# A change to a kernel

A Trainium2 kernel in raw Bass. Each change is traced through the code before it is run; then its result is given, and at the end why.

## The inputs

The reference program's inputs, by name, type and shape:

~~~text
x: float32 [50000, 256]
src: int32 [25000]
dst: int32 [25000]
edge_weight: float32 [25000]
L0_gnn_W1: float32 [256, 256]
L0_gnn_a_src1: float32 [4, 64]
L0_gnn_a_dst1: float32 [4, 64]
L0_gnn_b1: float32 [256]
L0_gnn_W2: float32 [256, 256]
L0_gnn_a_src2: float32 [4, 64]
L0_gnn_a_dst2: float32 [4, 64]
L0_gnn_b2: float32 [256]
L1_gnn_Wq: float32 [256, 256]
L1_gnn_Wk: float32 [256, 256]
L1_gnn_Wv: float32 [256, 256]
L2_gnn_W: float32 [256, 256]
L2_gnn_b: float32 [256]
L2_gnn_mag_w: float32 [1, 256]
L2_gnn_mag_b: float32 [1]
L2_gnn_attn_w: float32 [1, 512]
L3_gnn_W6: float32 [256, 256]
L3_gnn_b6: float32 [256]
L3_gnn_W7: float32 [256, 256]
L3_gnn_b7: float32 [256]
L3_gnn_Wp: float32 [256, 256]
L3_gnn_bp: float32 [256]
~~~

## The kernel

This version passes the check below. Parts that the changes do not touch are left out, as marked.

~~~python
import concourse.bass as bass
from concourse import mybir
from contextlib import ExitStack
F32 = mybir.dt.float32
I32 = mybir.dt.int32
BF16 = mybir.dt.bfloat16
ALU = mybir.AluOpType
ACT = mybir.ActivationFunctionType
AX = mybir.AxisListType
P = 128
D = 256
KB = D // P
UNROLL = 2
G = 4
CH = 7
GS = 7
SLOTS = 3
PIECES = (slice(0, 4), slice(4, 7))
# ... lines 19 to 22 left out
F2W = 264
# ... lines 24 to 26 left out
RSQRT = {1.0: (0.7311611771583557, -3.7272350788116455, 5.669443130493164, -4.5601983070373535, 2.474468946456909),
         16.0: (1.4623223543167114, -7.454470157623291, 22.677772521972656, -36.48158645629883, 39.59150314331055)}
ROOT = 16.0
def hold(eng, sem, value, passed):
    base = 0
    if type(sem) is Running:
        sem, base = sem.sem, sem.base
    if type(value) is int:
        if value > 0:
            eng.wait_ge(sem, base + value)
    else:
        eng.wait_ge(sem, value + base)
        eng.sem_inc(passed, 1)
# ... lines 40 to 43 left out
    def __init__(self, n, turn, s, unroll=UNROLL):
        self.n, self.turn, self.s, self.unroll = n, turn, s, unroll
    def back(self, lag):
        return At(self.n - lag, self.turn + (self.s - lag) // self.unroll, (self.s - lag) % self.unroll, self.unroll)
# ... lines 48 to 61 left out
    def alive(self, count):
        return type(self.n) is not int or 0 <= self.n < count
# ... lines 64 to 72 left out
    def go(self, ins):
        self.n += 1
        ins.then_inc(self.sem, 1)
        return self.n
    def need(self, n):
        self.eng.wait_ge(self.sem, n)
    def __call__(self, ins):
        self.need(self.go(ins))
def take(steps, count=None):
    while count is None or count > 0:
        if next(steps, "end") == "end":
            return
        if count is not None:
            count -= 1
def rsqrt(nc, link, y, v, a, times=1.0, h=None):
    V = nc.vector
    h = v if h is None else h
    scale, c3, c2, c1, c0 = RSQRT[times]
# ... lines 91 to 112 left out
    V = nc.vector
# ... lines 114 to 132 left out
    V = nc.vector
# ... lines 134 to 145 left out
    V = nc.vector
# ... lines 147 to 157 left out
def gnn_program(nc, x, src, dst, edge_weight, W1, a_src1, a_dst1, b1, W2, a_src2, a_dst2, b2,
# ... lines 159 to 167 left out
    NG = T // G
# ... lines 169 to 191 left out
    with ctx:
        def sb(name, shape, dt=F32, on=ctx):
            return on.enter_context(nc.sbuf_tensor(name, shape, dt))
# ... lines 195 to 202 left out
        wl = sb("wl", [P, KB, F2W])
# ... lines 204 to 214 left out
        rbl = sb("rbl", [P, F2W])
# ... lines 216 to 257 left out
            def sb(self, name, shape, dt=F32):
                return sb(name + self.tag, shape, dt, self.st)
            def ps(self, name, shape, dt=F32):
                return self.st.enter_context(nc.psum_tensor(name + self.tag, shape, dt))
# ... lines 262 to 269 left out
        with Phase() as ph:
            NB = -(-T // P)
# ... lines 272 to 276 left out
            raw = [ph.sb(f"raw{k}", [P, NB, P], I32) for k in range(3)]
# ... lines 278 to 295 left out
            with nc.Block() as block:
# ... lines 297 to 312 left out
                def _(sp):
# ... lines 314 to 322 left out
                    with nc.allow_non_contiguous_dma(reason="one column of 256 elements"):
                        sp.dma_start(wl[:, :, 258:259], mag_w.rearrange("a (k p) -> p k a", p=P)).then_inc(s_in, 16)
# ... lines 325 to 329 left out
                    sp.dma_start(rbl[:, 0:D], bL.partition_broadcast(P)).then_inc(s_in, 16)
                    sp.dma_start(rbl[:, 258:259], mag_b.partition_broadcast(P)).then_inc(s_in, 16)
# ... lines 332 to 365 left out
                def _(pool):
                    nc.gpsimd.memset(raw[0][:, :, :], 0).then_inc(s_pad, 1)
                    nc.gpsimd.memset(raw[1][:, :, :], OOB).then_inc(s_pad, 1)
                    nc.gpsimd.memset(raw[2][:, :, :], -1).then_inc(s_pad, 1)
                    nc.gpsimd.memset(rows[3][:, :, :], 0.0).then_inc(s_pad, 1)
                    nc.gpsimd.memset(w1[:, :, D:F2W], 0.0).then_inc(s_pad, 1)
                    nc.gpsimd.memset(w2[:, :, D:F2W], 0.0).then_inc(s_pad, 1)
                    nc.gpsimd.memset(wl[:, :, 259:F2W], 0.0).then_inc(s_pad, 1)
                    nc.gpsimd.memset(rbl[:, 259:F2W], 0.0).then_inc(s_pad, 1)
                    nc.gpsimd.memset(rb1[:, D:F2W], 0.0).then_inc(s_pad, 1)
                    nc.gpsimd.memset(rb2[:, D:F2W], 0.0).then_inc(s_pad, 1)
# ... lines 377 to 499 left out
        with Phase() as ph:
# ... lines 501 to 506 left out
            zm = ph.sb("zm", [P, G, D])
            g = ph.sb("g", [P, G, D])
            tt = [ph.sb(f"tt{k}", [P, 2, 4, P]) for k in range(3)]
            hr = ph.sb("hr", [P, 3, G, F2W])
            sq = ph.sb("sq", [P, G, D])
# ... lines 512 to 518 left out
            n2, em, th = ph.sb("n2", [P, 2, G]), ph.sb("em", [P, 2, G]), ph.sb("th", [P, G])
            fac, un, unc = ph.sb("fac", [P, 2, G]), ph.sb("un", [P, G]), ph.sb("unc", [P, G])
# ... lines 521 to 528 left out
            tp = [ph.ps(f"tp{k}", [P, 4, P]) for k in range(2)]
            mm = [ph.ps(f"mm{k}", [P, 2, 512]) for k in range(3)]
# ... lines 531 to 563 left out
            with nc.Block() as block:
# ... lines 565 to 718 left out
                def _(act):
                    pa = ph.passed["act"]
                    act.wait_ge(s["pad"], 1)
                    nc.scalar.activation(warm[:, :], warm[:, :], ACT.Exp).then_inc(s["warm"], 1)
                    act.wait_ge(s["warm"], 1)
                    def copy_turned(at, stage, j, k, halves=(0, 1)):
                        hold(act, s[f"mm{stage}_h"], j.n * 2, pa)
                        for q in halves:
                            hold(act, s["tp_h"], turns_before(at, stage) + (q + 1), pa)
                            nc.scalar.activation(tt[k][:, q, :, :], tp[q][:, :, :], ACT.Copy).then_inc(s["t_h"], 1)
                    def first_rows(n):
                        if 0 <= n < U:
# ... lines 731 to 733 left out
                            for r in range(G):
                                relu = nc.scalar.activation(h1[:, r, :], xin[:, n % XS, r, :], ACT.Relu,
                                                            bias=nm[:, (n + 1) % 2, r:r + 1],
                                                            scale=rt[:, (n + 1) % 2, r:r + 1])
                                if r % 2:
                                    relu.then_inc(s["h1_h"], 1)
                    def third_product(d, q):
                        hold(act, s["mmc_h"], d.n * 2 + (q + 1), pa)
                        nc.scalar.activation(hr[:, d.n % 3, 2 * q:2 * q + 2, :], mm[PAIR["c", q]][:, :, 0:F2W],
                                             ACT.Copy).then_inc(s["hr_h"], 1)
                    def unit(at):
# ... lines 745 to 747 left out
                        if z.alive(U):
                            hold(act, s["f1_h"], z.n * 2 + 2, pa)
                            hold(act, s["g"], z.n * 2, pa)
                            nc.scalar.activation(zm[:, :, :], f1o[:, z.n % OS, :, 0:D], ACT.Relu, scale=-1.0)\
                                .then_inc(s["zm"], 1)
# ... lines 753 to 756 left out
                        if z.alive(U):
                            hold(act, s["zm"], z.n + 1, pa)
                            nc.scalar.activation(zm[:, :, :], zm[:, :, :], ACT.Exp, scale=-1.0).then_inc(s["exp"], 1)
# ... lines 760 to 763 left out
                        if c.alive(U):
                            hold(act, s["stats"], at.n + 2, pa)
                            hold(act, h2_out[c.n % OS], 16 * (c.n // OS), pa)
                            for r in range(G):
                                last = nc.scalar.activation(h2[:, c.n % OS, r, :], x1[:, c.slot4, r, :], ACT.Relu,
                                                            bias=nm[:, at.slot, G + r:G + r + 1],
                                                            scale=rt[:, at.slot, G + r:G + r + 1])
                            last.then_inc(s["h2"], 1)
                        if d.alive(U):
# ... lines 773 to 778 left out
                            nc.scalar.activation(em[:, d.slot, :], em[:, d.slot, :], ACT.Exp, scale=-1.0)\
                                .then_inc(s["sq"], 1)
                        if c.alive(U):
                            copy_turned(at, "c", c, 2)
                        if e.alive(U):
# ... lines 784 to 786 left out
                            for r in range(G):
                                last = nc.scalar.activation(ho[:, e.slot, r, 0:258], hr[:, e.n % 3, r, 0:258], ACT.Copy,
                                                            scale=fac[:, e.slot, r:r + 1])
# ... lines 790 to 794 left out
                def _(dve):
# ... lines 796 to 801 left out
                    def alive(n):
                        return 0 <= n < U
# ... lines 804 to 869 left out
                    def unit(n):
# ... lines 871 to 900 left out
                        for q in range(2):
# ... lines 902 to 906 left out
                            if q == 0 and alive(d):
                                hold(dve, s["hr_h"], d * 2 + 2, pv)
                                V.tensor_scalar(em[:, d % 2, :], hr[:, d % 3, :, 258], -87.0, None, ALU.max)\
                                    .then_inc(s["em"], 1)
# ... lines 911 to 949 left out
        class EdgePass(Phase):
            def __init__(self, width, gathers, table, scatters=False):
                self.width, self.gathers, self.out, self.scatters = width, gathers, table, scatters
            def __enter__(self):
# ... lines 954 to 958 left out
                self.rows = self.sb("rows", [P, 2, G, self.width])
                self.got = [self.sb(f"got{k}", [P, 2, G, t.shape[1]]) for k, (t, c) in enumerate(self.gathers)]
                self.put = self.sb("put", [P, 2, G, self.out.shape[1]])
# ... lines 962 to 966 left out
                self.done = {k: self.sem(k) for k in ("msg", "acc", "rows", "used", "put", "start",
# ... lines 968 to 978 left out
            def start_act(self, act):
                act.wait_ge(self.done["start"], 1)
                nc.scalar.activation(self.warm[:, :], self.warm[:, :], ACT.Exp).then_inc(self.done["warm"], 1)
# ... lines 982 to 1038 left out
            def accumulate(self, pe, at, t):
# ... lines 1040 to 1044 left out
                hold(pe, d["rows"], tile - 1, pp)
                acc = self.acc[t % 2][:, 0:self.width]
# ... lines 1047 to 1049 left out
                hold(pe, d["rows"], tile, pp)
                before = self.rows[:, sl, t - 1, :] if t else self.rows[:, 1 - sl, G - 1, :]
                nc.tensor.matmul(acc, self.carry[:, sl, t * P:(t + 1) * P], before, start=False,
                                 stop=True).then_inc(d["acc"], 1)
            def take_rows(self, act, at, t):
                d, pa = self.done, self.passed["act"]
                hold(act, d["acc"], at.n * G + (t + 1), pa)
                nc.scalar.activation(self.rows[:, at.slot, t, :], self.acc[t % 2][:, 0:self.width],
                                     ACT.Copy).then_inc(d["rows"], 1)
        def turn(nc, rows2, bank):
            for k in range(KB):
                last = nc.tensor.transpose(bank[:, k, :], rows2[:, k * P:(k + 1) * P], ident[:, :])
            return last
        def product(acc, lhs, w):
            for k in range(KB):
                last = nc.tensor.matmul(acc, lhs[:, k, :], w[:, k, :], start=(k == 0), stop=(k == KB - 1))
            return last
# ... lines 1067 to 1075 left out
        class SoftPass(Phase):
# ... lines 1077 to 1079 left out
            def __enter__(self):
# ... lines 1081 to 1088 left out
                self.rows = self.sb("rows", [P, 2, GS, self.width])
                self.crow = self.sb("crow", [P, self.width])
                self.got = self.sb("got", [P, SLOTS, GS, self.src[0].shape[1]])
                if self.dst is not None:
                    self.aim = self.sb("aim", [P, SLOTS, GS, self.dst[0].shape[1]])
                self.put = self.sb("put", [P, 2, GS, self.out.shape[1]])
                self.lg = self.sb("lg", [P, GS, self.kinds, H])
                self.top = self.sb("top", [P, GS, H])
                self.wt = self.sb("wt", [P, 2, (self.kinds * GS + 1) * H])
# ... lines 1098 to 1101 left out
                self.back = self.ps("back", [P, GS + 1, H])
# ... lines 1103 to 1106 left out
                self.done = {k: self.sem(k) for k in ("start", "warm", "ch", "top", "turned", "most", "back", "diff", "wt",
# ... lines 1108 to 1126 left out
            def ratio(self, n):
                return self.wt[:, n % 2, self.kinds * GS * self.h:(self.kinds * GS + 1) * self.h]
# ... lines 1129 to 1134 left out
            def start_act(self, act):
                act.wait_ge(self.done["start"], 1)
                nc.scalar.activation(self.warm[:, :], self.warm[:, :], ACT.Exp).then_inc(self.done["warm"], 1)
# ... lines 1138 to 1142 left out
            def gather(self, pool, n, k, bound, free, count):
# ... lines 1144 to 1148 left out
                for t in range(GS):
                    nc.gpsimd.indirect_dma_start(
                        out=buf[:, n % SLOTS, t, :], out_offset=None, in_=table,
                        in_offset=bass.IndirectOffsetOnAxis(ap=index[:, n * GS + t, col:col + 1], axis=0),
                        bounds_check=bound[k], oob_is_err=False).then_inc(arrived[n % SLOTS].sem, 16)
# ... lines 1154 to 1227 left out
            def differences(self, dve, n):
# ... lines 1229 to 1233 left out
                V.tensor_scalar(self.ratio(n), self.back[:, GS, :], 0.0, None, ALU.min).then_inc(self.done["diff"], 1)
            def exponents(self, act, n):
                hold(act, self.done["diff"], n + 1, None)
                nc.scalar.activation(self.wt[:, n % 2, :], self.wt[:, n % 2, :], ACT.Exp).then_inc(self.done["wt"], 1)
            def carried(self, dve, n, steps=iter(())):
                hold(dve, self.done["wt"], n + 1, None)
                hold(dve, self.done["rows"], n * GS, None)
                hold(dve, self.done["acc"], (n - 1) * GS + 1, None)
                if n == 0:
                    dve.wait_ge(self.done["start"], 1)
                V, H, before = nc.vector, self.h, self.rows[:, 1 - n % 2, GS - 1, :]
                c = D // H
                V.tensor_tensor(self.crow[:, 0:D].rearrange("p (h c) -> p h c", h=H),
                                before[:, 0:D].rearrange("p (h c) -> p h c", h=H),
                                self.ratio(n).unsqueeze(2).to_broadcast([P, H, c]), ALU.mult)
                take(steps, 1)
                V.tensor_tensor(self.crow[:, D:D + H], before[:, D:D + H], self.ratio(n), ALU.mult)\
                    .then_inc(self.done["crow"], 1)
# ... lines 1252 to 1268 left out
            def accumulate(self, pe, n, t):
# ... lines 1270 to 1274 left out
                hold(pe, d["rows"], tile - 1, None)
                acc = self.acc[tile % 2][:, 0:w]
# ... lines 1277 to 1279 left out
                hold(pe, d["rows"], tile, None)
                nc.tensor.matmul(acc, self.carry[:, s, t * P:(t + 1) * P],
                                 self.rows[:, s, t - 1, :] if t else self.crow[:, :], start=False, stop=True)\
                    .then_inc(d["acc"], 1)
# ... lines 1284 to 1287 left out
                hold(act, d["acc"], tile + 1, None)
# ... lines 1289 to 1323 left out
        def within(n):
            return 0 <= n < NS
# ... lines 1326 to 1330 left out
        with SoftPass(HQ, 2, D + HQ, (F1, 0), (F1, 1), F2) as ph:
# ... lines 1332 to 1336 left out
            zm = ph.sb("zm", [P, GS, D])
            den = ph.sb("den", [P, GS, HQ])
            gt = ph.sb("gt", [P, 2, KB, P])
            tp = ph.ps("tp", [P, KB, P])
            mm = ph.ps("mm", [P, 512])
# ... lines 1342 to 1428 left out
            with nc.Block() as block:
                @block.gpsimd
                def _(pool):
# ... lines 1432 to 1434 left out
                    def group(n):
                        if within(n):
                            ph.gather(pool, n, 0, bound, d["acc"], (n - 2) * GS)
# ... lines 1438 to 1460 left out
                def _(dve):
# ... lines 1462 to 1475 left out
                    def group(n):
                        a, b, x, c = n, n - 1, n - 2, n - 3
# ... lines 1478 to 1490 stand in the diff
                                    ph.make_way(dve)
                            last.then_inc(d["g"], 1)
                            ph.make_way(dve)
                        if within(b):
                            hold(dve, d["tp"], (b - 2) * GS, None)
                            for k in PIECES:
                                last = V.tensor_tensor(by_head(o[:, b % SLOTS, k, :], HQ),
                                                       by_head(ph.aim[:, b % SLOTS, k, 0:D], HQ),
                                                       per_head(ph.w_own(b)[:, k, :], D // HQ), ALU.mult)
                                if k is PIECES[0]:
# ... lines 1501 to 1506 left out
                        if within(x):
                            hold(dve, d["crow"], x + 1 if x == NS - 1 else x + 2, None)
                            hold(dve, d["own"], x + 1, None)
                            ph.gat_output(dve, link, x, o[:, x % SLOTS, :, :], den[:, :, :]).then_inc(d["x"], 1)
# ... lines 1511 to 1518 left out
                def _(pe):
                    turn_for_totals(pe)
                    def group(n):
# ... lines 1522 to 1524 left out
                        for t in range(GS + 2):
# ... lines 1526 to 1534 left out
                            if within(c) and 1 <= t <= GS:
# ... lines 1536 to 1539 left out
                                turn(nc, o[:, c % SLOTS, t - 1, :], tp).then_inc(d["tp"], 1)
                            if within(c) and t >= 2:
# ... lines 1542 to 1544 left out
                                nc.tensor.matmul(mm[:, 0:F2W], gt[:, m % 2, 0, :], w2[:, 0, :], start=True, stop=False)
                                nc.tensor.matmul(mm[:, 0:D], ones3[:, :], b2_parts[:, :], start=False, stop=False)
                                nc.tensor.matmul(mm[:, 0:F2W], gt[:, m % 2, 1, :], w2[:, 1, :], start=False, stop=True)\
                                    .then_inc(d["mm"], 1)
                    every(3, group)
                @block.scalar
                def _(act):
                    ph.start_act(act)
                    def group(n):
# ... lines 1554 to 1556 left out
                        for t in range(GS + 2):
                            if within(b) and t < GS:
                                ph.take_rows(act, b, t)
                            if within(c) and 1 <= t <= GS:
                                m = c * GS + (t - 1)
                                hold(act, d["tp"], m + 1, None)
                                hold(act, d["mm"], m - 1, None)
                                nc.scalar.activation(gt[:, m % 2, :, :], tp[:, :, :], ACT.Copy).then_inc(d["gt"], 1)
                            if within(c) and t >= 2:
                                m = c * GS + (t - 2)
                                hold(act, d["mm"], m + 1, None)
                                nc.scalar.activation(ph.put[:, c % 2, t - 2, :], mm[:, 0:F2W], ACT.Copy)\
                                    .then_inc(d["put"], 1)
                                if t == GS + 1:
# ... lines 1571 to 1590 stand in the diff
                    "carry_turned", "filled", "filled_turned")
            d = ph.done
# ... lines 1593 to 1601 left out
            tp = [ph.ps(f"tp{k}", [P, KB, P]) for k in range(2)]
# ... lines 1603 to 1608 left out
            fours = [(ph.acc[0], 0), (ph.acc[1], 0), (ph.turned, 0), (ph.turned, 512)]
# ... lines 1610 to 1661 left out
            with nc.Block() as block:
                @block.gpsimd
                def _(pool):
                    ph.start_pool(pool)
                    bound = [pool.to_reg(N + EP - 1)]
                    def group(n):
                        if within(n):
                            ph.gather(pool, n, 0, bound, d["acc"], (n - 2) * GS)
# ... lines 1670 to 1696 left out
                def _(dve):
# ... lines 1698 to 1708 left out
                    def group(n):
# ... lines 1710 to 1723 left out
                        if within(x):
                            s = x % 2
                            row = x1[:, s, :, :]
                            hold(dve, d["crow"], x + 1 if x == NS - 1 else x + 2, None)
# ... lines 1728 to 1734 left out
                        if within(x):
                            link.need(given)
                            for k in PIECES:
# ... lines 1738 to 1746 left out
                def _(pe):
                    turn_for_fill(pe)
                    def turned_row(e, t):
                        if within(e) and t < GS:
# ... lines 1751 to 1753 left out
                            turn(nc, ph.put[:, e % 2, t, :], tp[m % 2]).then_inc(d["tp"], 1)
                    def query(e, t):
                        if within(e) and t < GS:
# ... lines 1757 to 1759 left out
                            product(qm[:, :], gt[:, m % 2, :, :], wq).then_inc(d["qm"], 1)
# ... lines 1761 to 1776 left out
                def _(act):
                    ph.start_act(act)
                    def take_turned(e, t):
                        if within(e) and t < GS:
                            m = e * GS + t
                            hold(act, d["tp"], m + 1, None)
                            hold(act, d["qm"], m - 1, None)
                            nc.scalar.activation(gt[:, m % 2, :, :], tp[m % 2][:, :, :], ACT.Copy).then_inc(d["gt"], 1)
                    def take_query(e, t):
                        if within(e) and t < GS:
                            m = e * GS + t
                            hold(act, d["qm"], m + 1, None)
                            nc.scalar.activation(qo[:, e % 2, t, :], qm[:, :], ACT.Copy).then_inc(d["q"], 1)
                    def rectified(c, t):
                        if within(c):
                            if t == 0:
                                hold(act, d["stats"], c + 1, None)
                                ph.free_put(act, c)
                                hold(act, d["tp"], (c - 1) * GS, None)
                            nc.scalar.activation(ph.put[:, c % 2, t, :], x1[:, c % 2, t, :], ACT.Relu,
                                                 bias=nm[:, c % 2, t:t + 1], scale=rt[:, c % 2, t:t + 1])\
# ... lines 1798 to 1818 left out
        with EdgePass(D + NH, [(H2, 7), (Q2, 8)], HL) as ph:
            ph.step("tp", "ht", "kvm", "kv", "score", "exp", "x2", "stats", "h", "tp3", "h3", "mm", "raw",
                    "hr", "sq", "xl")
            d = ph.done
            xe = ph.sb("xe", [P, 2, G, D])
            ht = ph.sb("ht", [P, 2, KB, P])
# ... lines 1825 to 1827 left out
            o = ph.sb("o", [P, G, D])
            x2 = ph.sb("x2", [P, 2, G, D])
# ... lines 1830 to 1846 stand in the diff
                @block.gpsimd
                def _(pool):
# ... lines 1849 to 1851 left out
                    def group(at):
                        ph.gather(pool, at, 0, bound, d["tp"], at.n * G - G)
# ... lines 1854 to 1883 left out
                def _(pe):
                    pp = ph.passed["pe"]
                    def group(at):
                        b, c, e, f = at.back(1), at.back(2), at.back(4), at.back(5)
                        if at.alive(NG):
                            ph.gathered(pe, at, 0, pp)
                        for t in range(G):
                            if at.alive(NG):
                                hold(pe, d["ht"], at.n * G + (t - 1), pp)
                                turn(nc, ph.got[0][:, at.slot, t, :], tp[t % 2]).then_inc(d["tp"], 1)
                            p, q = (at, t - 1) if t else (b, G - 1)
                            if p.alive(NG):
                                m = p.n * G + q
                                hold(pe, d["ht"], m + 1, pp)
                                hold(pe, d["kv"], m - 1, pp)
                                product(kv[q % 2][:, :], ht[:, q % 2, :, :], wkv).then_inc(d["kvm"], 1)
                            if e.alive(NG):
                                hold(pe, d["h"], e.n * G + (t + 1), pp)
                                hold(pe, d["h3"], e.n * G + t, pp)
                                turn(nc, h[:, e.slot, t, :], tp3).then_inc(d["tp3"], 1)
                            if c.alive(NG):
                                ph.accumulate(pe, c, t)
                            p, q = (e, t - 1) if t else (f, G - 1)
# ... lines 1907 to 1914 stand in the diff
                    link = Chain(dve, d["ch"])
                    pv = ph.passed["dve"]
# ... lines 1917 to 1922 stand in the diff
                            link.need(n)
                            yield from layernorm_stats(nc, link, st, mean[:, :], dm[:, :], var[:, 0:G])
                        if y.alive(NG):
                            hold(dve, d["sq"], y.n * G + G, pv)
                            link.need(scored[0])
                            V.tensor_scalar(fac[:, :], em[:, y.slot, :], 1.0, None, ALU.add)
# ... lines 1929 to 1931 left out
                            ready = link.go(V.reciprocal(fac[:, :], fac[:, :]))
# ... lines 1933 to 1937 left out
                        if y.alive(NG):
                            link.need(ready)
                            n = link.go(V.scalar_tensor_tensor(fac[:, :], fac[:, :], 1.5 / ROOT, rsq[:, G:2 * G],
                                                               ALU.mult, ALU.mult))
# ... lines 1942 to 1949 stand in the diff
                            rows = ph.rows[:, v.slot, :, :]
                            nd = link.go(V.tensor_scalar(den[:, :, :], rows[:, :, D:D + NH], 1e-9, None, ALU.add))
# ... lines 1952 to 1961 left out
                            dve.sem_inc(d["xl"], 1)
                            for t in range(G):
# ... lines 1964 to 1969 stand in the diff
                            n = link.go(V.tensor_tensor(pr[:, :, :], kvs[:, b.slot, :, 0:D], ph.got[1][:, b.slot, :, :],
                                                        ALU.mult))
# ... lines 1972 to 1977 left out
                                                        ALU.mult, ALU.min))
                            take(steps, 1)
# ... lines 1980 to 2007 stand in the diff
                                            per_head(sc[:, :, :], D // NH), ALU.mult)
                            V.tensor_copy(ph.msg[:, b.slot, :, D:D + NH], sc[:, :, :]).then_inc(d["msg"], 1)
# ... lines 2010 to 2016 left out
                def _(act):
                    pa = ph.passed["act"]
                    ph.start_act(act)
                    def rectified(v, r):
                        if v.alive(NG):
# ... lines 2022 to 2024 left out
                            nc.scalar.activation(h[:, v.slot, r, :], x2[:, v.slot, r, :], ACT.Relu,
                                                 bias=nm[:, v.slot, r:r + 1], scale=rt[:, v.slot, r:r + 1])\
                                .then_inc(d["h"], 1)
                    def squares(f, r):
                        if f.alive(NG):
                            if r == 0:
# ... lines 2031 to 2037 stand in the diff
                        if c.alive(NG):
                            hold(act, d["used"], c.n - 1, pa)
                        for t in range(G):
                            n = at.n * G + t
# ... lines 2042 to 2048 stand in the diff
                                    hold(act, d["msg"], p.n - 1, pa)
                                hold(act, d["kvm"], p.n * G + (q + 1), pa)
                                nc.scalar.activation(kvs[:, p.slot, q, :], kv[q % 2][:, :], ACT.Copy)\
                                    .then_inc(d["kv"], 1)
                            if e.alive(NG):
                                hold(act, d["tp3"], e.n * G + (t + 1), pa)
                                hold(act, d["mm"], e.n * G + (t - 1), pa)
                                nc.scalar.activation(h3[:, t % 2, :, :], tp3[:, :, :], ACT.Copy).then_inc(d["h3"], 1)
                            if c.alive(NG):
# ... lines 2058 to 2079 stand in the diff
                    "filled", "filled_turned")
            d = ph.done
            xe, he = ph.sb("xe", [P, 2, GS, D]), ph.sb("he", [P, GS, D])
            hc = ph.sb("hc", [P, 2, GS, D])
            sq = ph.sb("sq", [P, GS, D])
# ... lines 2085 to 2148 left out
            with nc.Block() as block:
                @block.gpsimd
                def _(pool):
                    ph.start_pool(pool)
                    bound = [pool.to_reg(N + EP - 1)]
                    def group(n):
                        if within(n):
                            ph.gather(pool, n, 0, bound, d["acc"], (n - 2) * GS)
# ... lines 2157 to 2180 left out
                def _(dve):
# ... lines 2182 to 2185 left out
                    def lengths(c):
                        if not within(c):
                            return
                        hold(dve, d["sq"], c + 1, None)
# ... lines 2190 to 2212 left out
                    def group(n):
                        a, b, x, c, y = n, n - 1, n - 2, n - 3, n - 4
                        longs, parts, ends = lengths(c), shares(x), scales(y)
                        if within(a):
                            s = a % SLOTS
                            ph.gathered(dve, a)
# ... lines 2219 to 2230 stand in the diff
                            V.tensor_scalar(ph.top[:, :, 0], ph.lg[:, :, 0, 0], -1e9, None, ALU.max)\
                                .then_inc(d["top"], 1)
                        if within(b):
                            ph.controlled(dve, b)
# ... lines 2235 to 2240 stand in the diff
                            hold(dve, d["turned"], a + 1, None)
                            hold(dve, d["most"], a, None)
# ... lines 2243 to 2267 left out
                        if within(x):
                            hold(dve, d["crow"], x + 1 if x == NS - 1 else x + 2, None)
                            hold(dve, he_in, 16 * (x + 1), None)
                            hold(dve, d["sq"], x - 1, None)
# ... lines 2272 to 2285 left out
                def _(pe):
                    turn_for_fill(pe)
                    def group(n):
                        a, b = n, n - 1
                        if within(a):
                            ph.turn_scores(pe, a)
                        for t in range(GS):
# ... lines 2293 to 2299 stand in the diff
                def _(act):
                    ph.start_act(act)
                    def group(n):
# ... lines 2303 to 2311 left out
                        if within(a):
                            ph.gathered(act, a)
                            hold(act, d["wt"], a + 1, None)
                            hold(act, d["top"], a + 1, None)
                            for t in range(GS):
                                rows = ph.got[:, a % SLOTS, t, 0:259]
                                nc.scalar.activation(rows, rows, ACT.Copy, scale=ph.w_edge(a)[:, t, :])\
                                    .then_inc(d["scaled"], 1)
                        if within(x):
                            hold(act, d["hc"], x + 1, None)
                            hold(act, d["unc"], x - 1, None)
                            hold(act, d["sq"], x, None)
                            for t in range(GS):
                                last = nc.scalar.activation(sq[:, t, :], hc[:, x % 2, t, :], ACT.Square,
                                                            accum_out=n2[:, x % 2, t:t + 1])
                            last.then_inc(d["sq"], 1)
                    every(3, group)
        class TurnedPass(Phase):
            def __init__(self, table, col, out, scatters=False, held=2):
                self.table, self.col, self.out, self.scatters, self.held = table, col, out, scatters, held
            def __enter__(self):
# ... lines 2333 to 2337 left out
                self.got = self.sb("got", [P, self.held, G, D])
                self.put = self.sb("put", [P, 2, G, D])
                self.acc = [self.ps(f"acc{k}", [P, G, KB, P]) for k in range(2)]
# ... lines 2341 to 2343 left out
                self.done = {k: self.sem(k) for k in ("start", "sel", "acc", "agg", "put")}
# ... lines 2345 to 2352 left out
            def gather(self, pool, at, bound, free, count):
                hold(pool, free, count, self.passed["pool"])
                for t in range(G):
                    tile = at.n * G + t
                    nc.gpsimd.indirect_dma_start(
                        out=self.got[:, at.n % self.held, t, :], out_offset=None, in_=self.table,
# ... lines 2359 to 2362 left out
            def select(self, dve, at):
                pv, sl, V = self.passed["dve"], at.slot, nc.vector
                hold(dve, self.ctl_in[sl], 16 * (at.use + 1), pv)
                hold(dve, self.done["acc"], at.n * G - G, pv)
# ... lines 2367 to 2375 left out
            def accumulate(self, pe, at, t, values):
# ... lines 2377 to 2380 left out
                for k in range(KB):
                    last = nc.tensor.matmul(self.acc[sl][:, t, k, :], values[:, sl, t, k * P:(k + 1) * P],
                                            self.sel[:, sl, t, :], start=True, stop=True)
                last.then_inc(self.done["acc"], 1)
            def carry_on(self, dve, at, t, steps=iter(()), each=0):
                pv, sl, tile = self.passed["dve"], at.slot, at.n * G + t
                if t % 2 == 0:
                    hold(dve, self.done["acc"], at.n * G + (t + 2), pv)
                hold(dve, self.done["agg"], tile, pv)
                for k in range(KB):
                    before = (self.agg[:, sl, k, t * P - 1:t * P] if t else
                              self.agg[:, 1 - sl, k, G * P - 1:G * P])
                    last = nc.vector.scalar_tensor_tensor(self.agg[:, sl, k, t * P:(t + 1) * P],
                                                          self.mask[:, sl, t, :], before,
                                                          self.acc[sl][:, t, k, :], ALU.mult, ALU.add)
# ... lines 2396 to 2408 left out
        with TurnedPass(X3, 7, T7, held=4) as ph:
# ... lines 2410 to 2416 left out
            with nc.Block() as block:
# ... lines 2418 to 2496 left out
                def _(act):
                    pa = ph.passed["act"]
                    def group(at):
                        c = at.back(4)
                        if c.alive(NG):
                            ph.free_put(act, c, pa)
                            for o in range(2):
                                hold(act, d["m6"], c.n * 2 + (o + 1), pa)
                                nc.scalar.activation(ph.put[:, c.slot, 2 * o:2 * o + 2, :], m6[o][:, :, :],
                                                     ACT.Relu).then_inc(d["put"], 1)
                        if at.alive(NG):
# ... lines 2508 to 2511 left out
                            for r in range(G):
                                last = nc.scalar.activation(h[:, sl, r, :], ph.got[:, at.n % ph.held, r, :], ACT.Relu,
                                                            bias=nm[:, pair, col + r:col + r + 1],
                                                            scale=rt[:, pair, col + r:col + r + 1])
                            last.then_inc(d["h"], 1)
                    pipeline(act, NG, 4, group)
        with TurnedPass(T7, 9, out, scatters=True) as ph:
# ... lines 2519 to 2524 left out
            mm = [ph.ps(f"mm{k}", [P, 2, D]) for k in range(2)]
            e_in = ph.slots("e_in", 2)
            with nc.Block() as block:
# ... lines 2528 to 2586 left out
                def _(pe):
                    pp = ph.passed["pe"]
                    def group(at):
                        b, c, e = at.back(1), at.back(2), at.back(3)
                        for t in range(G):
# ... lines 2592 to 2605 left out
                            if e.alive(NG):
# ... lines 2607 to 2611 left out
                                if t % 2:
                                    last.then_inc(d["mm"], 1)
# ... lines 2614 to 2645 left out
~~~

## The check

Each version is built for the chip and then run in the instruction-level simulator with its race detector on. The run must end, and the outputs must be finite and agree with the reference within bounds. A version can fail by a data race, a semaphore race, a deadlock, NaN or inf, wrong values, a read of memory that it has not written, or a refusal by the build. The simulator fills memory that was never written with NaN and refuses most reads of bytes that still belong to an earlier tile. The race detector takes semaphore waits and drains, with what follows from them, as order. Queue order serves between TensorE's matmuls and transposes, except in the row-tile case below; on another engine it does not order a compute instruction's write after an earlier compute instruction's read, whatever the distance. It also counts as data races, when nothing orders them, two engines on one PSUM bank and 32-partition quadrant, reads included; two matmuls from different row tiles of one tiling mode into one bank and quadrant; and two Pool instructions in which different Q7 cores both read or both write the same 16 partitions, the cores being counted from each operand's start partition. A wait on an engine's compute instruction covers its earlier compute instructions. Most reads of SBUF or PSUM bytes last written under another tensor's name are refused, padding included.

## Change 1, to the kernel above

~~~diff
--- before.py
+++ after.py
@@ -1478,13 +1478,13 @@
                         if within(a):
                             ph.gat_scores(dve, link, a, D)
                         if within(b):
+                            ph.carried(dve, b)
                             ph.gat_message(dve, b)
                             ph.select(dve, b).then_inc(d["msg"], 1)
                             ph.make_way(dve)
-                            ph.carried(dve, b)
                         if within(c):
+                            hold(dve, d["exp"], c + 1, None)
                             for k in PIECES:
-                                hold(dve, d["exp"], 2 * c + (1 if k is PIECES[0] else 2), None)
                                 last = V.scalar_tensor_tensor(o[:, c % SLOTS, k, :], zm[:, k, :], -1.0,
                                                               o[:, c % SLOTS, k, :], ALU.add, ALU.max)
                                 if k is PIECES[0]:
@@ -1571,20 +1571,16 @@
                                     hold(act, d["put"], (c + 1) * GS, None)
                                     nc.scalar.activation(scores_of(c),
                                                          ph.put[:, c % 2, :, D:D + 2 * HQ], ACT.Copy)
-                            if within(a) and t == 6:
+                            if within(a) and t == 4:
                                 ph.exponents(act, a)
-                            if within(x) and t >= 6:
-                                for k in range(2):
-                                    if t == 6 + k:
-                                        if k == 0:
-                                            hold(act, d["x"], x + 1, None)
-                                            hold(act, d["g"], x, None)
-                                        nc.scalar.activation(zm[:, PIECES[k], :], o[:, x % SLOTS, PIECES[k], :], ACT.Relu,
-                                                             scale=-1.0).then_inc(d["neg"], 1)
-                                    if t == 7 + k:
-                                        hold(act, d["neg"], 2 * x + k + 1, None)
-                                        nc.scalar.activation(zm[:, PIECES[k], :], zm[:, PIECES[k], :], ACT.Exp, scale=-1.0)\
-                                            .then_inc(d["exp"], 1)
+                            if within(x) and t == 6:
+                                hold(act, d["x"], x + 1, None)
+                                hold(act, d["g"], x, None)
+                                nc.scalar.activation(zm[:, :, :], o[:, x % SLOTS, :, :], ACT.Relu, scale=-1.0)\
+                                    .then_inc(d["neg"], 1)
+                                hold(act, d["neg"], x + 1, None)
+                                nc.scalar.activation(zm[:, :, :], zm[:, :, :], ACT.Exp, scale=-1.0)\
+                                    .then_inc(d["exp"], 1)
                     every(3, group)
         with SoftPass(HQ, 2, D + HQ, (F2, 7), None, H2) as ph:
             ph.step("x1", "stats", "tp", "gt", "qm", "q", "chunks_turned", "chunk_sums", "sums_turned", "chunk_carry",
@@ -1830,17 +1826,17 @@
             den = ph.sb("den", [P, G, NH])
             h = ph.sb("h", [P, 2, G, D])
             h3 = ph.sb("h3", [P, 2, KB, P])
-            raw = ph.sb("raw", [P, 2, G, F2W])
-            hr = ph.sb("hr", [P, 2, G, F2W])
+            hr = ph.sb("hr", [P, 3, G, F2W])
             sq = ph.sb("sq", [P, G, D])
             em, n2, fac = ph.sb("em", [P, 2, G]), ph.sb("n2", [P, 2, G]), ph.sb("fac", [P, G])
             st, mean, dm = ph.sb("st", [P, G, 6]), ph.sb("mean", [P, G]), ph.sb("dm", [P, G])
             var, ra = ph.sb("var", [P, 2 * G]), ph.sb("ra", [P, 2 * G])
             rt, nm = ph.sb("rt", [P, 2, 2 * G]), ph.sb("nm", [P, 2, G])
-            tp = [ph.ps(f"tp{k}", [P, KB, P]) for k in range(2)]
+            tps = ph.ps("tps", [P, 2, KB, P])
+            tp = [tps[:, k, :, :] for k in range(2)]
             kv = [ph.ps(f"kv{k}", [P, 2 * D]) for k in range(2)]
             tp3 = ph.ps("tp3", [P, KB, P])
-            mm = ph.ps("mm", [P, 512])
+            mm = [ph.ps(f"mm{k}", [P, 512]) for k in range(2)]
             rs, rw = ph.sb("rs", [P, T]), ph.sb("rw", [P, T])
             xe_in, x2_out = ph.slots("xe_in", 2), ph.slots("x2_out", 2)
             with nc.Block() as block:
@@ -1907,8 +1903,8 @@
                             if p.alive(NG):
                                 m = p.n * G + q
                                 hold(pe, d["h3"], m + 1, pp)
-                                hold(pe, d["raw"], m, pp)
-                                product(mm[:, 0:F2W], h3[:, q % 2, :, :], wl).then_inc(d["mm"], 1)
+                                hold(pe, d["raw"], m - 1, pp)
+                                product(mm[q % 2][:, 0:F2W], h3[:, q % 2, :, :], wl).then_inc(d["mm"], 1)
                     pipeline(pe, NG, 5, group)
                 @block.vector
                 def _(dve):
@@ -1917,6 +1913,13 @@
                     V = nc.vector
                     link(V.memset(var[:, :], 1.0))
                     scored = [0]
+                    def taken(g, t):
+                        if g.alive(NG):
+                            if t == 0:
+                                hold(dve, d["sq"], (g.n - 2) * G, pv)
+                            hold(dve, d["mm"], g.n * G + (t + 1), pv)
+                            V.tensor_tensor(hr[:, g.n % 3, t, :], mm[t % 2][:, 0:F2W], rbl[:, :], ALU.add)\
+                                .then_inc(d["raw"], 1)
                     def shifts(v, y, n):
                         rsq, ready = rt[:, v.slot, :], None
                         if v.alive(NG):
@@ -1942,8 +1945,9 @@
                             yield
                             link.need(n)
                     def group(at):
-                        b, v, f, y = at.back(1), at.back(3), at.back(5), at.back(6)
+                        b, v, e, f, y = at.back(1), at.back(3), at.back(4), at.back(5), at.back(6)
                         n = None
+                        taken(f, 2)
                         if v.alive(NG):
                             hold(dve, d["rows"], (v.n + 1) * G, pv)
                             hold(dve, xe_in[v.slot], 16 * (v.use + 1), pv)
@@ -1964,6 +1968,11 @@
                                 last = V.bn_stats(st[:, t, :], x2[:, v.slot, t, :])
                             n = link.go(last)
                         steps = shifts(v, y, n)
+                        taken(f, 3)
+                        if f.alive(NG):
+                            hold(dve, d["raw"], (f.n + 1) * G, pv)
+                            V.tensor_scalar(em[:, f.slot, :], hr[:, f.n % 3, :, 258], -87.0, None, ALU.max)\
+                                .then_inc(d["hr"], 1)
                         if b.alive(NG):
                             hold(dve, d["kv"], (b.n + 1) * G, pv)
                             ph.gathered(dve, b, 1, pv)
@@ -1980,28 +1989,22 @@
                             link.need(n)
                             V.tensor_scalar(sc[:, :, :], sc[:, :, :], -5.0, None, ALU.max).then_inc(d["score"], 1)
                         take(steps, 1)
-                        if f.alive(NG):
-                            hold(dve, d["raw"], (f.n + 1) * G, pv)
-                            hold(dve, d["sq"], f.n * G - G, pv)
-                            for t in range(G):
-                                n = link.go(V.tensor_tensor(hr[:, f.slot, t, :], raw[:, f.slot, t, :], rbl[:, :], ALU.add))
-                                take(steps, 1)
-                            link.need(n)
-                            V.tensor_scalar(em[:, f.slot, :], hr[:, f.slot, :, 258], -87.0, None, ALU.max)\
-                                .then_inc(d["hr"], 1)
-                            take(steps, 1)
+                        taken(e, 0)
+                        take(steps, 1)
                         if b.alive(NG):
                             hold(dve, d["acc"], b.n * G - G, pv)
                             ph.select(dve, b)
+                            take(steps, 1)
+                        taken(e, 1)
                         take(steps)
                         if y.alive(NG):
                             ph.free_put(dve, y, pv)
                             for t in range(G):
-                                last = V.tensor_scalar(ph.put[:, y.slot, t, 0:258], hr[:, y.slot, t, 0:258], fac[:, t:t + 1],
+                                last = V.tensor_scalar(ph.put[:, y.slot, t, 0:258], hr[:, y.n % 3, t, 0:258], fac[:, t:t + 1],
                                                        None, ALU.mult)
                             last.then_inc(d["put"], 1)
                             scored[0] = link.go(V.tensor_tensor(hl_score[:, bass.ds(y.n * G, G)],
-                                                                hr[:, y.slot, :, 257], fac[:, :], ALU.mult))
+                                                                hr[:, y.n % 3, :, 257], fac[:, :], ALU.mult))
                         if b.alive(NG):
                             hold(dve, d["exp"], b.n + 1, pv)
                             V.tensor_tensor(heads(ph.msg[:, b.slot, :, 0:D], NH), heads(kvs[:, b.slot, :, D:2 * D], NH),
@@ -2031,7 +2034,7 @@
                                 hold(act, d["hr"], f.n + 1, pa)
                                 hold(act, d["put"], f.n - 1, pa)
                                 nc.scalar.activation(em[:, f.slot, :], em[:, f.slot, :], ACT.Exp, scale=-1.0)
-                            nc.scalar.activation(sq[:, r, :], hr[:, f.slot, r, 0:D], ACT.Square,
+                            nc.scalar.activation(sq[:, r, :], hr[:, f.n % 3, r, 0:D], ACT.Square,
                                                  accum_out=n2[:, f.slot, r:r + 1]).then_inc(d["sq"], 1)
                     def group(at):
                         b, c, v, e, f, y = (at.back(k) for k in range(1, 7))
@@ -2042,7 +2045,7 @@
                             if at.alive(NG):
                                 hold(act, d["tp"], n + 1, pa)
                                 hold(act, d["kvm"], n - 1, pa)
-                                nc.scalar.activation(ht[:, t % 2, :, :], tp[t % 2][:, :, :], ACT.Copy).then_inc(d["ht"], 1)
+                                nc.scalar.activation(ht[:, t % 2, :, :], tp[t % 2], ACT.Copy).then_inc(d["ht"], 1)
                             p, q = (at, t - 1) if t else (b, G - 1)
                             if p.alive(NG):
                                 if q == 0:
@@ -2058,22 +2061,15 @@
                                 ph.take_rows(act, c, t)
                             if t < 3:
                                 rectified(e, t + 1)
-                            p, q = (e, t - 1) if t else (f, G - 1)
-                            if p.alive(NG):
-                                hold(act, d["mm"], p.n * G + (q + 1), pa)
-                                if q == 0:
-                                    hold(act, d["hr"], p.n - 1, pa)
-                                nc.scalar.activation(raw[:, p.slot, q, :], mm[:, 0:F2W], ACT.Copy).then_inc(d["raw"], 1)
                             if t == 0:
-                                squares(y, 1)
                                 squares(y, 2)
-                            if t == 1:
                                 squares(y, 3)
                             if b.alive(NG) and t == 2:
                                 hold(act, d["score"], b.n + 1, pa)
                                 nc.scalar.activation(sc[:, :, :], sc[:, :, :], ACT.Exp).then_inc(d["exp"], 1)
                         rectified(v, 0)
                         squares(f, 0)
+                        squares(f, 1)
                     pipeline(act, NG, 6, group)
         with SoftPass(1, 1, 259, (HL, 7), None, X3) as ph:
             ph.step("scaled", "hc", "sq", "unc", "tanh", "tiles_turned", "tile_sums", "sums_turned", "tile_carry", "carry_turned",
@@ -2219,12 +2215,6 @@
                             hold(dve, d["diff"], a, None)
                             scored = link.go(V.tensor_tensor(ph.lg[:, :, 0, 0], ph.got[:, s, :, D],
                                                              aim_score[:, a * GS:(a + 1) * GS], ALU.add))
-                        if within(b):
-                            hold(dve, d["wt"], b + 1, None)
-                            hold(dve, d["rows"], b * GS, None)
-                            hold(dve, d["acc"], (b - 1) * GS + 1, None)
-                            V.tensor_scalar(ph.crow[:, :], ph.rows[:, 1 - b % 2, GS - 1, :], ph.ratio(b), None,
-                                            ALU.mult).then_inc(d["crow"], 1)
                         if within(a):
                             link.need(scored)
                             hold(dve, d["turned"], a, None)
@@ -2235,6 +2225,12 @@
                             hold(dve, d["acc"], (b - 1) * GS, None)
                             ph.select(dve, b).then_inc(d["msg"], 1)
                         take(ends, 1)
+                        if within(b):
+                            hold(dve, d["wt"], b + 1, None)
+                            hold(dve, d["rows"], b * GS, None)
+                            hold(dve, d["acc"], (b - 1) * GS + 1, None)
+                            V.tensor_scalar(ph.crow[:, :], ph.rows[:, 1 - b % 2, GS - 1, :], ph.ratio(b), None,
+                                            ALU.mult).then_inc(d["crow"], 1)
                         if within(a):
                             s = a % 2
                             hold(dve, ph.pen_in[s], 16 * (a // 2 + 1), None)
@@ -2293,7 +2289,7 @@
                             if within(b):
                                 hold(pe, d["scaled"], b * GS + (t + 1), None)
                                 ph.accumulate(pe, b, t)
-                            if within(a) and t == 3:
+                            if within(a) and t == 2:
                                 ph.turn_back(pe, a)
                     every(1, group)
                 @block.scalar
~~~

### Trace

1. Hunks in order.
 - First SoftPass, vector: `ph.carried(dve, b)` moves ahead of `gat_message` and `select`. The two `exp` waits become one, `exp >= c + 1`.
 - First SoftPass, scalar: `exponents` moves from t == 6 to t == 4. Relu and Exp on `zm` become one instruction each, and `neg` and `exp` are counted once per chunk.
 - EdgePass allocations: `raw` is dropped and `hr` gets 3 slots. `tp` becomes two halves of one PSUM tensor `tps`, and `mm` becomes two tensors.
 - EdgePass, PE: the `raw` wait becomes `m - 1` and the product goes to `mm[q % 2]`.
 - EdgePass, vector: `taken` reads `mm` directly, adds `rbl`, writes `hr` and increments `raw`. The old f block goes, `em` moves, and `y` reads use `y.n % 3`.
 - EdgePass, scalar: the `mm` to `raw` copy goes, the squares are re-placed, and `tp[t % 2]` is read as an AP.
 - Last SoftPass: the `crow` product moves after `select`, and `turn_back` moves from t == 3 to t == 2.

2. First SoftPass, `carried` earlier. It waits `wt >= b+1`, `rows >= b*GS` and `acc >= (b-1)*GS+1`. For group n=2, b=1: wt>=2, rows>=7, acc>=1. The `wt` comes from scalar group 1 at t == 4. The 7 rows come from scalar group 1's `take_rows(act, b, t)` for chunk 0, whose message and crow the vector engine issued in its own group 1. Nothing in that chain asks for chunk 1's message, so it does not close on itself.

3. `exp` and `neg` counts. Is any count off? For x=0: `neg` reaches 1, the wait is `x + 1` = 1, then `exp` reaches 1. The vector wait for c=0 is 1, and for c=5 it is 6. `zm` is overwritten only after `hold(act, d["g"], x, None)`, so chunk x-1 has been consumed. In-place Exp follows the `neg` wait. The counts agree.

4. `exponents` at t == 4. It waits `diff >= n+1`, and diff depends on PE's `turn_back`, whose position in this pass is left out. By then the scalar engine has issued `take_rows` for t=0..4, `gt` for t-1=3 and `put` for t-2=2. PE trips up to t=5 need rows below 5, gt through index 3 and put through index 2, all issued. A later turn_back position cannot be judged from the printed lines.

5. EdgePass PSUM. `tps` is [128, 2, 2, 128] fp32, so 2*2*128*4 = 2048 bytes per partition, exactly one bank. Before, `tp0` and `tp1` were separate 1 KiB tensors. Now `tp[0]` is bytes 0..1023 and `tp[1]` bytes 1024..2047 of one bank, on all four quadrants. The Trainium skill's PSUM page says accesses by two engines to one bank and quadrant collide even at disjoint columns, so order is needed by bank, not by half.

6. Which waits order PE's writes against the scalar reads of that bank? PE: `hold(pe, d["ht"], at.n * G + (t - 1), pp)` then `turn(nc, ph.got[0][:, at.slot, t, :], tp[t % 2])`. Scalar: `hold(act, d["tp"], n + 1, pa)`, a `kvm` hold, then the copy out of `tp[t % 2]`, incrementing `ht`. The PE hold is unchanged: for tile n it asks ht >= n-1, so tiles 0..n-2 are copied and tile n-1 may still be being read.

7. First trip, at.n=0. t=0: the hold value is -1, so in the prologue no wait is needed; PE writes `tp[0]`, tp=1. `b`, `c` and `e` are dead, so no other PE work follows. t=1: the hold value is 0, again no wait, and PE transposes tile 1 into `tp[1]`. Meanwhile scalar, at tp>=1, copies `tp[0]`. One engine reads and PE writes the same bank and quadrants. The product that waits `ht >= m + 1` = 1 stands after the turn at t=1, so it does not help. `ph.gathered(pe, at, 0, pp)` stands before t=0 only, and concerns the gathered rows.

8. Middle trip: could other PE waits order copy n-1 before turn n? In trip t-1, after turn n-1, PE issues product n-2 (ht >= n-1), `tp3` of e (h, h3), the accumulate for c (rows up to its trip t-2), and the `mm` product of (e, t-2), which waits h3 of t-2 and `raw >= m-1`. Scalar issues `ht` copy n-1 in its trip t-1, after the h3 copy and `take_rows` of trip t-2. So all those waits are met by scalar instructions earlier than copy n-1; `raw` now comes from the vector engine and follows `mm` products. None covers copy n-1, so the conflict persists in steady state, at t=3 for instance: ht >= n-1 only.

9. Could `tps` span two banks so that the halves separate? A 2048-byte tensor at a bank start fills one bank; with unsplit 1 KiB tensors sharing banks the old pair would already have conflicted. One bank for the pair also fits `mm` growing by one bank while `tp` shrinks by one.

10. Rest of EdgePass. `mm[q % 2]`: PE for m waits raw >= m-1, so the vector read of m-2, same bank, has ended. `taken` for (f,2) and (f,3) in the next group needs only PE trips t=3 and t=0, and PE's (f,3) needs raw of (f,0) and (f,1), issued in the previous vector group. No cycle appears.
`hr` slot reuse: writing g waits `sq >= (g.n - 2) * G`, so chunk g-3 is squared. The vector's own reads of chunk g-3 end with `scored[0] = link.go(...)`; later `link.need(n)` values exceed that count and come before `taken(e, 0)` where b is alive. `em` follows the `raw` wait of (f.n+1)*G. VectorE reads one PSUM operand and one SBUF operand, which is legal.

11. Last SoftPass. `crow` for b waits wt, rows and acc as before; only its place changes, and it still stands before `hold(dve, d["turned"], a + 1, None)`. PE at t=0 needs crow b+1, then reaches `turn_back` at t=2. The `most` source is in left-out lines; the printed part shows no loop.

12. Weighing. The earlier pass shows no fault in the printed lines. The EdgePass bank conflict arises on the very first group, with no wait between PE's second transpose and scalar's copy of the first, and it is counted though the columns are disjoint. It ranks ahead of anything possible in the left-out lines of step 4. The forecast is a data race of the PSUM bank kind on `tps`.

Verdict before the run: it fails with a data race (chance of passing: 4 in 100).

### Result

The version failed with a data race.

~~~text
PsumBankConflict: PSUM bank conflict (core 0): Activation READ(tps_5) and the earlier PE WRITE(tps_5) both use PSUM bank 2, partitions 0-31, and nothing orders them: the earlier instruction is PE instruction #8806 and engine Activation is only synchronized with PE instructions through #8804.
Prior Instruction I-43153 :  PE Matmult out=[dt.float32@tps_5_set+384:[[512, 128], [1, 128]]] in=[dt.float32@ident_set:[[128, 128], [1, 128]], dt.float32@got0_5_set+384:[[2048, 128], [1, 128]]] start_tensor_calc=True stop_tensor_calc=True is_transpose=True tile_size=(128, 128) tile_position=(0, 0)  update:S[tp_5]++1
Current Instruction I-51140 : ACT Activation wait:S[tp_5]>=1 out=[dt.float32@ht_5_set:[[512, 128], [1, 256]]] in=[dt.float32@tps_5_set:[[512, 128], [1, 256]], 0, 1, 0] func=ActivationFunctionType.Copy  update:S[ht_5]++1
~~~

## Trying a fix

Step 7 found this. `tps_5+384` is the second transpose of tile 1, PE #8806; the reader is tile 0's copy, synchronized only through #8804 by `S[tp_5]>=1`. One bank needs `ht >= n` before turn n; splitting `tps` again would likely exceed eight banks.

~~~diff
--- before.py
+++ after.py
@@ -1886,5 +1886,5 @@
                         for t in range(G):
                             if at.alive(NG):
-                                hold(pe, d["ht"], at.n * G + (t - 1), pp)
+                                hold(pe, d["ht"], at.n * G + t, pp)
                                 turn(nc, ph.got[0][:, at.slot, t, :], tp[t % 2]).then_inc(d["tp"], 1)
                             p, q = (at, t - 1) if t else (b, G - 1)
~~~

Turn n now follows copy n-1, and copy n follows turn n through `tp`, so reads and writes of the bank alternate. Copy n-1 needs only turn n-1 and products through n-3, all issued before turn n, so no cycle appears. The number of `hold` calls is unchanged. What remains is a fault hidden later, in the new `hr` handling or in the last pass's moved `turn_back`, whose waits are partly left out. Chance of passing: 77 in 100.

The patched version failed with a data race.

~~~text
RaceCondition: Single-core race (core 0)
WRITE(sq_5) without proper synchronization with prior op WRITE(sq_5) which is Activation instruction #5526, but this WRITE is only synchronized with Activation instructions through #5524.
Prior Instruction I-53910 : ACT Activation out=[dt.float32@sq_5_set:[[1024, 128], [1, 256]], dt.float32@n2_5_set+4:[[8, 128], [1, 1]]] in=[dt.float32@hr_5_set+2112:[[3168, 128], [1, 256]], 0, 1, 0] func=ActivationFunctionType.Square  update:S[sq_5]++1
Current Instruction I-53917 : ACT Activation out=[dt.float32@sq_5_set:[[1024, 128], [1, 256]], dt.float32@n2_5_set:[[8, 128], [1, 1]]] in=[dt.float32@hr_5_set:[[3168, 128], [1, 256]], 0, 1, 0] func=ActivationFunctionType.Square  update:S[sq_5]++1
~~~

### A second try, on top of the first

The first fault is gone; one it hid shows. Both writes target `sq[:, 0]`. The prior, #5526, reads `hr_5+2112` (slot 2) with `n2` slot 1; the current reads `hr` slot 0 with `n2` slot 0, so they fit consecutive chunks f-1 and f. `squares(f, 0)` waits `hr >= f.n + 1` and `put >= f.n - 1`, which reaches only chunk f-2. Formerly `hr` was incremented after steps that likely held `sq` for y; the change moved that increment ahead of them. While b lives, ACT's `score` wait follows `kv` copies made after the previous squares, so the gap shows in the drain. A repair must order the earlier squares before `sq` is rewritten. A wait at r == 0 serves all four rows and leaves the moved `em` block in place.

~~~diff
--- before.py
+++ after.py
@@ -2033,4 +2033,5 @@
                             if r == 0:
                                 hold(act, d["hr"], f.n + 1, pa)
+                                hold(act, d["sq"], f.n * G, pa)
                                 hold(act, d["put"], f.n - 1, pa)
                                 nc.scalar.activation(em[:, f.slot, :], em[:, f.slot, :], ACT.Exp, scale=-1.0)
~~~

The wait counts G increments for each of the chunks before f. All come from instructions the scalar queue issued earlier, `squares(y, 2)` and `squares(y, 3)` at t == 0 last, so it cannot block itself. It also orders rows 1 to 3. The extra `hold` increments `passed` once more per group; the kernel already lets an engine wait on its own semaphore, as with `zm`. The last pass, with `crow` and `turn_back` moved, may not have run yet and remains the main risk. Chance of passing: 77 in 100.

The patched version passed the check.

The run confirms that the two waits together satisfy the check; the patched version was not run on a chip. The `ht` wait cures the bank fault and gives up the overlap of a turn with the previous copy. The moves of `crow` and `turn_back` passed but were not tested alone. The first try's remark on eight banks rests on the left-out allocation of `acc` and was not tried. The first forecast's "needs only" is too narrow: copy n-1 also stands behind earlier scalar waits, `score` among them. "`passed` once more per group" is false for plain int values, where `hold` adds none.

## Why change 1 failed

The Trainium skill's PSUM page gives the deciding rule: a TensorE write and a ScalarE read at the same time in one bank and quadrant raise `PSUM_COLLISION`, mostly with wrong data for the reader, disjoint columns included. Before the change the same lag-two guard served two PSUM tensors, likely one bank each, so a turn and the previous copy used different banks. A chip would be harmed where the two overlap in time.

The second fault has another rule: the check does not take the scalar engine's queue order as order between two writes of the same bytes. For this check, a scratch buffer that the scalar engine rewrites for each chunk needs a wait or a drain that covers the previous write, even though the same engine made it. Before the change that order came indirectly, likely through the vector engine's own wait on the squares ahead of its `hr` increment. No printed line reads `sq`; the sums in `n2` go to alternating slots, so the message shows no wrong value. The second wait does order the two writes, as the check asks, but nothing printed shows that it changes an output.

The trace in hindsight. Steps 5 to 7 decided the first fault: one bank for both halves, guard values -1 and 0 in the first group, and a `tp` wait met by tile 0 alone. The message's common bank settles step 9. Step 8's steady state agrees with the printed holds, though part of `accumulate` is unprinted and the message shows only one pair.

Step 10 followed the readers of `hr` and looked for cycles, but did not trace the re-placed squares from one chunk to the next, and so missed the second fault, which the first one hid. Step 12 accordingly weighed the left-out lines as the only other risk. Step 4 left `turn_back` open on left-out lines, and step 11 left `most` open there and took the `crow` wait of `accumulate` from unprinted lines. The patched version keeps both moves and passes, which settles them for the check.

To carry over. When separate PSUM buffers are merged into one bank, recheck every wait that lets one engine use one of them while another engine uses the next: a guard that keeps the halves apart does not keep two engines off one bank and quadrant. When a semaphore increment moves earlier, list what its waiters had been getting from the waits it used to follow, and follow them through the drain of the pipeline too.
